# A change to a kernel

A Trainium2 kernel in raw Bass. Each change is traced through the code before it is run; then its result is given, and at the end why.

## The inputs

From the reference program:

~~~python
kernel_name = 'mk_macaron_d1_jaxref_r8_57b42b'
~~~

The reference program's inputs, by name, type and shape:

~~~text
L0_attn_x: float32 [32, 256, 128]
L0_attn_W_qk: float32 [128, 256]
L0_attn_b_qk: float32 [256]
L0_attn_W_v: float32 [128, 256]
L0_attn_b_v: float32 [256]
L0_attn_W_g: float32 [128, 256]
L0_attn_b_g: float32 [256]
L0_attn_W_o: float32 [256, 128]
L0_attn_b_o: float32 [128]
L0_ffn_Wfc_s: float32 [128, 512]
L0_ffn_bfc_s: float32 [512]
L0_ffn_Wproj_s: float32 [512, 128]
L0_ffn_bproj_s: float32 [128]
L0_ffn_Wr: float32 [128, 8]
L0_ffn_Wfc: float32 [8, 128, 512]
L0_ffn_bfc: float32 [8, 512]
L0_ffn_Wproj: float32 [8, 512, 128]
L0_ffn_bproj: float32 [8, 128]
~~~

## The kernel

This version passes the check below. Parts that the changes do not touch are left out, as marked.

~~~python
import math
from contextlib import ExitStack
import numpy as np
import concourse.bass as bass
from concourse import mybir
F32 = mybir.dt.float32
F32R = mybir.dt.float32r
U32 = mybir.dt.uint32
I32 = mybir.dt.int32
ALU = mybir.AluOpType
ACT = mybir.ActivationFunctionType
AX = mybir.AxisListType
ds = bass.ds
P = 128
SEQ = 256
TB = SEQ // P
HEADS, KD, VD = 16, 8, 16
VB = HEADS * VD
HID = 512
NE = 8
EX = NE + 1
JOB = 512
SUB = JOB // P
CH = HID // P
TOKENS = 32 * SEQ
SEQS = TOKENS // SEQ
BLOCKS = TOKENS // P
HALF = BLOCKS // 2
TILES = TOKENS // JOB
GRAIN = JOB // 2
MOST = TOKENS // 2 // GRAIN
PAIR_JOBS = NE // 2
HALF_JOBS = -(-(TOKENS // GRAIN + NE - 1) // 2)
ENTRIES = HALF_JOBS + PAIR_JOBS
JOBS = 2 * HALF_JOBS
LN_EPS = 1e-5
RMS_EPS = float(np.finfo(np.float32).eps)
DENOM_LO, DENOM_HI = 1.0, 50000.0
UP_RING, G_RING = 3, 8
PAIRS = HEADS // 2
QUADS, A_RING = HEADS // 4, 2
# ... lines 42 to 47 stand in the diff
CAUSAL = 3 * P
ROW = 2 * HID
C_ID, C_BEFORE, C_IOTA = 0, P, 2 * P
C_LOWER = C_IOTA + NE
C_FULL = C_LOWER + NE * NE
C_EVEN = C_FULL + MOST
C_ENTRY = C_EVEN + PAIR_JOBS
C_END = C_ENTRY + 2 * ENTRIES
def job_order():
    shared = [("shared", t) for t in range(TILES)]
    pairs, whole = ([[("routed", HALF_JOBS * half + k) for k in ks] for half in range(2)]
                    for ks in (range(PAIR_JOBS), range(PAIR_JOBS, HALF_JOBS)))
    routed_order = []
    for half in range(2):
        for i, pair in enumerate(pairs[half]):
            routed_order += [pair] + whole[half][3 * i:3 * i + 3]
        routed_order += whole[half][3 * PAIR_JOBS:]
    assert sorted(routed_order) == sorted(pairs[0] + whole[0] + pairs[1] + whole[1])
    jobs, routed_before, shared_before, sets_before = [], 0, 0, 0
    for layer in range(2):
        order = shared[:SHARED_FIRST[layer]] + routed_order + shared[SHARED_FIRST[layer]:]
        for at, (kind, k) in enumerate(order):
            routed = kind == "routed"
            pair = routed and k % HALF_JOBS < PAIR_JOBS
            sets = range(sets_before, sets_before + (2 if pair else 1 if routed else 0))
            entry = ENTRIES * (k // HALF_JOBS) + (2 * (k % HALF_JOBS) if pair else k % HALF_JOBS + PAIR_JOBS)
            jobs.append({"n": len(jobs), "layer": layer, "routed": routed, "k": k, "half": k // HALF_JOBS if routed else None,
                         "first": at == 0, "last": at == len(order) - 1, "ordinal": routed_before if routed else shared_before,
                         "pair": pair, "sets": sets, "entry": entry})
            routed_before += routed
            shared_before += not routed
            sets_before += len(sets)
    return jobs
def set_users(jobs):
    return {s: (job, i) for job in jobs for i, s in enumerate(job["sets"])}
def down_schedule(jobs):
    users, slots, last = set_users(jobs), {}, -1
    for s, (job, i) in sorted(users.items()):
        free = users[s - 2][0]["n"] + 2 if s >= 2 else 0
        at = min(max(job["n"], free, last + (i > 0)), job["n"] + 1)
        assert at >= free
        slots.setdefault(at, []).append(s)
        last = at
    return slots
def ffn_programs(nc, m):
    sb, pb, sem = m["placed"]("ffn", m["region"]), m["bank"], m["sem"]
    jobs = job_order()
    of_layer = [[job for job in jobs if job["layer"] == layer] for layer in range(2)]
    routed_jobs = [job for job in jobs if job["routed"]]
    users, down_slots = set_users(jobs), down_schedule(jobs)
    x, w_hi, w_lo, ident = m["x"], m["w_hi"], m["w_lo"], m["ident"][:]
    slot, gate, ring, wr, biases = m["slot"], m["gate"], m["ring"], m["wr"], m["biases"]
    eps, half_neg, euler, egap = m["eps"], m["half_neg"], m["euler"], m["egap"]
    xn = sb("xn", [P, BLOCKS, P])
    again = m["placed"]("ffn_again", m["region"])
    w_up = [again("w_up2", [P, 2, HID], F32R)]
    w_down = [sb("w_down0", [P, 2, HID], F32R), again("w_down1", [P, 2, HID], F32R)]
    w_up = [sb(f"w_up{i}", [P, 2, HID], F32R) for i in range(2)] + w_up
    big_even = m["placed"]("ffn_big", m["region"] + 4 * (BLOCKS * P + 6 * HID))("big0", [P, 3 * JOB])
    h = [sb(f"h{i}", [P, 2 * JOB]) for i in range(4)]
    const, ones = sb("const", [P, C_END]), sb("ones", [P, P])
    before = const[:, C_BEFORE:C_BEFORE + P]
    xf = [sb(f"xf{i}", [P, JOB]) for i in range(2)]
    xj = [sb(f"xj{i}", [P, SUB, P]) for i in range(2)]
    stats = [sb(f"stats{i}", [P, SUB, 6]) for i in range(2)]
    mv = [sb(f"mv{i}", [P, SUB, 2]) for i in range(2)]
    veps, rstd = sb("veps", [P, SUB]), [sb(f"rstd{i}", [P, SUB]) for i in range(2)]
    mv1, veps1, rstd1, shifted = sb("mv1", [P, HALF, 2]), *(sb(n, [P, HALF]) for n in ("veps1", "rstd1", "shifted"))
    logits = sb("logits", [P, HALF, NE])
    gap, egap1 = sb("gap", [P, BLOCKS]), sb("egap1", [P, BLOCKS])
    best = [sb(f"best{i}", [P, HALF]) for i in range(2)]
    number, total, counts = sb("number", [P, HALF]), sb("total", [P, NE]), sb("counts", [P, NE])
    parts_of, start, end = (sb(n, [P, 2, NE]) for n in ("parts_of", "start", "end"))
    first_slot, whole_slots, shift = (sb(n, [P, NE]) for n in ("first_slot", "whole_slots", "shift"))
    pairs, above = sb("pairs", [P, 2, NE, NE]), sb("above", [P, PAIR_JOBS])
    pad, over, slot_f = sb("pad", [P, 1]), sb("over", [P, ENTRIES]), sb("slot_f", [P, BLOCKS])
    expert, table = sb("expert", [P, ENTRIES]), sb("table", [P, 2 * ENTRIES], I32)
    x_hi, x_lo = sb("x_hi", [P, JOB], F32R), sb("x_lo", [P, JOB], F32R)
    h_hi = [sb(f"h_hi{i}", [P, 2 * JOB], F32R) for i in range(2)]
    h_lo = [sb(f"h_lo{i}", [P, 2 * JOB], F32R) for i in range(2)]
    bias_up = [sb(f"bias_up{i}", [P, CH]) for i in range(UP_SETS)]
    bias_down = [sb(f"bias_down{i}", [P, 1]) for i in range(2)]
    y_sb, y_rows = xf[0], sb("y_rows", [P, SUB, P])
    staging = m["placed"]("ffn_stage", m["region"] + 4 * BLOCKS * P)
    stage = [staging(f"stage{i}", [P, ROW])[:] for i in range(STAGES)]
    up_ps = [pb(i) for i in range(UP_RING)]
    y_ps, t_ps, b_ps = pb(3), pb(4), pb(5)
    turn_ps, r_ps = pb(6), pb(7)
    logits_ps, counts_ps, total_ps = r_ps[:, 0:HALF * NE], r_ps[0:BLOCKS, HALF * NE:HALF * NE + NE], r_ps[:, HALF * NE + NE:HALF * NE + 2 * NE]
    loaded_x = [sem(f"loaded_x{i}") for i in range(3)]
    loaded_small, loaded_const = sem("loaded_small"), sem("loaded_const")
    loaded_w = [sem(f"loaded_w{i}") for i in range(STAGES)]
    w_hi_done, w_lo_done = sem("w_hi_done"), sem("w_lo_done")
    cleared, stored, preset = [sem(f"cleared{i}") for i in range(2)], sem("stored"), sem("preset")
    var_eps1, rstd1_done, shift_done = sem("var_eps1"), sem("rstd1_done"), sem("shift_done")
    stats_step, var_eps, rstd_done, xn_done = sem("stats_step"), sem("var_eps"), sem("rstd_done"), sem("xn_done")
    xn_turned, xf_done, logits_done = sem("xn_turned"), sem("xf_done"), sem("logits_done")
    route, gap_done, egap_done, gate_step = sem("route"), sem("gap_done"), sem("egap_done"), sem("gate_step")
    counted, placed, totalled = sem("counted"), sem("placed"), sem("totalled")
    table_done, slots_done = sem("table_done"), sem("slots_done")
    x_loaded = [sem(f"x_loaded{i}") for i in range(2)]
    x_turned, x_hi_done, x_lo_done = sem("x_turned"), sem("x_hi_done"), sem("x_lo_done")
    m["x_turned"] = x_turned
    up_ready, down_ready = [sem(f"up_ready{i}") for i in range(UP_SETS)], sem("down_ready")
# ... lines 152 to 158 stand in the diff
        at = SUB * (job["k"] % HALF_JOBS)
# ... lines 160 to 167 stand in the diff
    def block_and_choice(k):
        return k // BLOCKS % 2 * HALF + k % BLOCKS // 2, k % 2
    def sync_const(sp):
        sp.dma_start(const[:], m["const_dram"]).then_inc(loaded_const, 16)
    def sync_load(sp):
        sp.dma_start(x[:, 0:2 * SUB, :], m["x_dram"][:, 0:2 * SUB, :]).then_inc(loaded_x[0], 16)
        sp.dma_start(ident, m["ident_dram"]).then_inc(loaded_small, 16)
        sync_const(sp)
        for dst, src in ((wr[:], m["wr_dram"]), (biases[:], m["bias_dram"])):
            sp.dma_start(dst, src).then_inc(loaded_small, 16)
        sp.dma_start(x[:, 2 * SUB:HALF, :], m["x_dram"][:, 2 * SUB:HALF, :]).then_inc(loaded_x[1], 16)
        sync_weights(sp, 0)
        sp.dma_start(x[:, HALF:, :], m["x_dram"][:, HALF:, :]).then_inc(loaded_x[2], 16)
        sync_clear(sp, 0)
        for e in range(1, STAGES):
            sync_weights(sp, e)
        sync_clear(sp, 1)
        for e in range(STAGES, EX):
            sync_weights(sp, e)
        sp.wait_ge(w_lo_done, EX)
    def sync_weights(sp, e):
        if e >= STAGES:
            sp.wait_ge(w_lo_done, e - STAGES + 1)
        up, down = m["w_dram"][e]
        sp.dma_start(stage[e % STAGES][:, 0:HID], up).then_inc(loaded_w[e % STAGES], 16)
        sp.dma_start(stage[e % STAGES][:, HID:].rearrange("p (c n) -> p c n", c=CH), down).then_inc(loaded_w[e % STAGES], 16)
    def sync_clear(sp, half):
        if half == 0:
            sp.wait_ge(preset, 2)
        for t in range(HALF_JOBS):
            sp.dma_start(m["x_slots"][half][:, SUB * t:SUB * (t + 1), :], y_rows[:]).then_inc(cleared[half], 16)
    def load_job(sp, job):
# ... lines 200 to 206 stand in the diff
        for at, s in enumerate(job["sets"]):
            e = sp.value_load(table[0:1, job["entry"] + at:job["entry"] + at + 1], min_val=1, max_val=NE)
# ... lines 209 to 216 stand in the diff
            sp.dma_start(bias_up[s % UP_SETS][:], biases[:, ds(e, 1), 0:CH].squeeze(1)).then_inc(up_ready[s % UP_SETS], 16)
    def sync_jobs(sp, layer):
        for job in of_layer[layer]:
            if job["routed"]:
                load_job(sp, job)
                place_up(sp, job)
    def sync_store(sp, half):
        for t in range(half * TILES // 2, (half + 1) * TILES // 2):
            sp.wait_ge(combined, gathers(1, half)[0] + 2 * SUB * (t - half * TILES // 2 + 1))
            sp.wait_ge(x_updated, TILES + t + 1)
            sp.dma_start(m["out_dram"][:, SUB * t:SUB * (t + 1), :], x[:, SUB * t:SUB * (t + 1), :]).then_inc(stored, 16)
    def sync_end(sp):
        sp.wait_ge(stored, 16 * TILES)
        for half in range(2):
            sp.wait_ge(cleared[half], 16 * HALF_JOBS)
        sp.wait_ge(y_stored, 16 * 2 * JOBS)
    def turn_rows(pe, layer, t):
        at = TILES * layer + t
        pe.wait_ge(xn_done, SUB * (at + 1))
        in_head = t < HALF_TILES
        back = 2 if in_head else 1
        if at >= back:
            pe.wait_ge(xf_done, at - back + 1)
        if t == HALF_TILES:
            pe.wait_ge(slots_done, 2 * layer + 1)
        bank = t_ps if in_head and t % 2 == 0 else turn_ps
        for j in range(SUB):
            last = pe.transpose(bank[:, j * P:(j + 1) * P], xn[:, SUB * t + j, :], ident)
        last.then_inc(xn_turned, 1)
    def score_rows(pe, layer, t):
        pe.wait_ge(xf_done, TILES * layer + t + 1)
        if t == HALF_TILES:
            pe.wait_ge(route, PLACE * 2 * layer + ROUTE + 3)
        for j in range(SUB):
            cols = slice((SUB * (t % HALF_TILES) + j) * NE, (SUB * (t % HALF_TILES) + j + 1) * NE)
            last = pe.matmul(logits_ps[:, cols], xf[t % 2 if t < HALF_TILES else 1][:, j * P:(j + 1) * P], wr[:], start=True, stop=True)
        last.then_inc(logits_done, 1)
    def count_rows(pe, q):
        chosen = chosen_of(q)
        pe.wait_ge(loaded_const, 16 * (q // 2 + 1))
        pe.wait_ge(route, PLACE * q + ROUTE)
        for e in range(NE):
            last = pe.matmul(counts_ps[:, e:e + 1], chosen[:, e, :], ones[:, 0:1], start=True, stop=True)
        last.then_inc(counted, 1)
    def place_rows(pe, q):
        chosen, ahead = chosen_of(q), ahead_of(q)
        pe.wait_ge(route, PLACE * q + ROUTE + 2)
        pe.matmul(total_ps, ones[0:BLOCKS, :], counts[0:BLOCKS, :], start=True, stop=True).then_inc(totalled, 1)
        pe.matmul(turn_ps, before, chosen.rearrange("p e c -> p (e c)"), start=True, stop=False)
        pe.matmul(turn_ps, ones[0:BLOCKS, :], ahead.rearrange("p e c -> p (e c)"), start=False, stop=True).then_inc(placed, 1)
    def tensor_route(pe, layer):
        if layer == 0:
            pe.wait_ge(loaded_small, 48)
        for t in range(HALF_TILES):
            turn_rows(pe, layer, t)
            if t:
                score_rows(pe, layer, t - 1)
        score_rows(pe, layer, HALF_TILES - 1)
        count_rows(pe, 2 * layer)
        place_rows(pe, 2 * layer)
    def tensor_between(pe, layer, i):
        t = HALF_TILES + i - TURN_AT
        if HALF_TILES <= t - 1 < TILES:
            score_rows(pe, layer, t - 1)
        if HALF_TILES <= t < TILES:
# ... lines 282 to 288 left out
    def tensor_jobs(pe, layer):
        def turn(job):
            if job["routed"]:
                pe.wait_ge(x_loaded[job["ordinal"] % 2], 16 * (job["ordinal"] // 2 + 1))
            else:
                pe.wait_ge(xn_done, SUB * (TILES * layer + job["k"] + 1))
# ... lines 295 to 297 left out
            last.then_inc(x_turned, 1)
# ... lines 299 to 345 left out
            pe.wait_ge(w_lo_done, 1)
        turn(mine[0])
        for i, job in enumerate(mine):
            up(job)
            if i + 1 < len(mine):
                turn(mine[i + 1])
            if i >= 2:
                back(mine[i - 2])
            if i >= 1:
                down(mine[i - 1])
            tensor_between(pe, layer, i)
        back(mine[-2])
        down(mine[-1])
        back(mine[-1])
    def take_turned(act, layer, t):
        at = TILES * layer + t
        act.wait_ge(xn_turned, at + 1)
        in_head = t < HALF_TILES
        back = 2 if in_head else 1
        if at >= back:
            act.wait_ge(logits_done, at - back + 1)
        act.activation(xf[t % 2 if in_head else 1][:], t_ps if in_head and t % 2 == 0 else turn_ps, ACT.Copy).then_inc(xf_done, 1)
    def round_weights(act, e):
        act.wait_ge(loaded_w[e % STAGES], 32 * (e // STAGES + 1))
        act.activation(w_hi[:, e, :], stage[e % STAGES], ACT.Copy).then_inc(w_hi_done, 1)
    def scalar_route(act, layer):
        if layer == 0:
            act.wait_ge(loaded_small, 48)
        for t in range(HALF_TILES):
            take_turned(act, layer, t)
            if layer == 0 and t == 3:
                round_weights(act, 0)
    def scalar_between(act, layer, i):
        t = HALF_TILES + i
        if t < TILES:
            act.wait_ge(shift_done, layer + 1)
            for j in range(SUB):
                n = SUB * t + j
                act.activation(xn[:, n, :], x[:, n, :], ACT.Identity, bias=shifted[:, n - HALF:n - HALF + 1],
                               scale=rstd1[:, n - HALF:n - HALF + 1]).then_inc(xn_done, 1)
        t = HALF_TILES + i - TURN_AT - 1
        if HALF_TILES <= t < TILES:
            take_turned(act, layer, t)
        if layer == 0 and 1 <= i - SPLIT_AT < EX:
            round_weights(act, i - SPLIT_AT)
    def scalar_jobs(act, layer):
        def take_x(job):
            n = job["n"]
            act.wait_ge(x_turned, n + 1)
            if n:
                act.wait_ge(up_done, CH * n)
            act.activation(x_hi[:], t_ps, ACT.Copy).then_inc(x_hi_done, 1)
        def place_down(s):
            job, at = users[s]
            act.wait_ge(table_done, 2 * layer + job["half"] + 1)
# ... lines 401 to 408 stand in the diff
            for i, part in enumerate((w_hi, w_lo)):
                act.activation(w_down[s % 2][:, i, :], part[:, ds(e, 1), HID:].squeeze(1), ACT.Copy)
            act.activation(bias_down[s % 2][:], biases[:, ds(e, 1), CH:CH + 1].squeeze(1), ACT.Copy).then_inc(down_ready, 1)
        def hidden(job):
            n = job["n"]
            bias = [bias_up[s % UP_SETS][:] for s in job["sets"]] or [biases[:, 0, 0:CH]]
            for c in range(CH):
                if c % 2 == 0 and n >= 2:
                    act.wait_ge(lo_done, 2 * n - 3 + c // 2)
                act.wait_ge(up_done, CH * n + c + 1)
                to = h[2 * (n % 2) + c // 2][:, (c % 2) * JOB:(c % 2 + 1) * JOB]
                for cols, added in zip(shares(job), bias):
                    last = act.activation(to[:, cols], up_ps[c % UP_RING][:, cols], ACT.Gelu_apprx_tanh, bias=added[:, c:c + 1])
                last.then_inc(gelu_done, 1)
                if c == 1:
                    for s in down_slots.get(n, ()):
                        if users[s][0]["layer"] == layer:
                            place_down(s)
        def take_y(job):
            n = job["n"]
            act.wait_ge(down_half, 2 * n + 2)
            if job["routed"]:
                act.wait_ge(down_ready, job["sets"][-1] + 1)
            if not job["first"]:
                act.wait_ge(y_turned, n)
            bias = [bias_down[s % 2][:] for s in job["sets"]] or [biases[:, 0, CH:CH + 1]]
            for cols, added in zip(shares(job), bias):
                last = act.activation(y_sb[:, cols], y_ps[:, cols], ACT.Identity, bias=added)
            last.then_inc(y_taken, 1)
        def take_rows(job):
            act.wait_ge(y_turned, job["n"] + 1)
            if job["ordinal"]:
                act.wait_ge(y_stored, 16 * job["ordinal"])
            else:
                for half in range(2):
                    act.wait_ge(cleared[half], 16 * HALF_JOBS)
            act.activation(y_rows[:].rearrange("p j c -> p (j c)"), b_ps, ACT.Copy).then_inc(rows_done, 1)
            act.wait_ge(rows_done, job["ordinal"] + 1)
            act.dma_start(rows_of(m["y_slots"], job), y_rows[:]).then_inc(y_stored, 16)
        mine = of_layer[layer]
        take_x(mine[0])
        for i, job in enumerate(mine):
            if i >= 2:
                take_y(mine[i - 2])
            hidden(job)
            if i + 1 < len(mine):
                take_x(mine[i + 1])
            if i >= 2 and mine[i - 2]["routed"]:
                take_rows(mine[i - 2])
            scalar_between(act, layer, i)
        take_y(mine[-2])
        for s in down_slots.get(mine[-1]["n"] + 1, ()):
            if users[s][0]["layer"] == layer:
                place_down(s)
        if mine[-2]["routed"]:
# ... lines 464 to 480 left out
    def ahead_of(q):
        return third(q, 1)[0:BLOCKS, :].rearrange("p (e c) -> p e c", e=NE)
    def row_stats(dve, layer, t):
        at, scaled = TILES * layer + t, HALF_TILES * layer + t
        if layer == 0:
            dve.wait_ge(loaded_x[0 if t < 2 else 1 if t < HALF_TILES else 2], 16)
        if t < HALF_TILES and scaled >= 2:
# ... lines 488 to 491 left out
        for j in range(SUB):
            to = mv[t % 2][:, j, :] if t < HALF_TILES else mv1[:, SUB * (t - HALF_TILES) + j, :]
# ... lines 494 to 497 left out
    def vector_between(dve, layer, i, routing):
        if layer == 0 and 2 <= i - SPLIT_AT < EX + 1:
            split_weights(dve, i - SPLIT_AT - 1)
        for _ in range(ROUTING_STEPS.get(i, 0)):
            next(routing, None)
    def choose_and_place(dve, q):
        layer, half = q // 2, q % 2
# ... lines 505 to 513 left out
        if half:
            if layer:
                dve.wait_ge(combined, gathers(layer, 0)[0])
# ... lines 517 to 520 left out
        dve.wait_ge(logits_done, TILES * layer + HALF_TILES * (half + 1))
# ... lines 522 to 548 left out
        dve.tensor_copy(counts[0:BLOCKS, :], counts_ps).then_inc(route, 1)
        spread = [BLOCKS, NE, BLOCKS]
        dve.tensor_tensor(ahead, counts_ps.unsqueeze(2).to_broadcast(spread), before[0:BLOCKS, 0:BLOCKS].unsqueeze(1).to_broadcast(spread),
# ... lines 552 to 622 left out
        by_column = [P, NE, BLOCKS]
# ... lines 624 to 641 left out
        dve.tensor_copy(slot[:, half * BLOCKS:(half + 1) * BLOCKS], slot_f[:]).then_inc(slots_done, 1)
    def vector_route(dve, layer):
        for t in range(HALF_TILES):
# ... lines 645 to 649 left out
        normalise(dve, layer, HALF_TILES - 1)
        middle = HALF_TILES + 6
        for t in range(HALF_TILES, middle):
            row_stats(dve, layer, t)
        for step, _ in enumerate(choose_and_place(dve, 2 * layer)):
            if step == ROUTE:
                for t in range(middle, TILES):
# ... lines 657 to 659 left out
    def normalise(dve, layer, t):
        dve.wait_ge(rstd_done, HALF_TILES * layer + t + 1)
# ... lines 662 to 673 left out
    def combine(dve, k):
        n, choice = block_and_choice(k)
        dve.wait_ge(gathered[k % G_RING], 16 * (k // G_RING + 1))
        dve.wait_ge(x_updated, counted_here["updates"])
        if choice:
            dve.wait_ge(combined, k)
        dve.scalar_tensor_tensor(x[:, n, :], ring[:, k % G_RING, :], gate[:, choice, n:n + 1], x[:, n, :],
                                 ALU.mult, ALU.add).then_inc(combined, 1)
        counted_here["combined"] = k + 1
    def vector_jobs(dve, layer, meanwhile):
# ... lines 684 to 691 left out
            if n:
                dve.wait_ge(down_half, 2 * n - 1 + s)
            dve.tensor_copy(h_hi[s][:], buf[:]).then_inc(hi_done, 1)
            dve.wait_ge(hi_done, 2 * n + s + 1)
            dve.tensor_tensor(h_lo[s][:], buf[:], h_hi[s][:].bitcast(F32), ALU.subtract).then_inc(lo_done, 1)
        def update(job):
            t = job["k"]
            dve.wait_ge(y_turned, job["n"] + 1)
            if counted_here["combined"]:
                dve.wait_ge(combined, counted_here["combined"])
            rows = x[:, SUB * t:SUB * (t + 1), :].rearrange("p j c -> p (j c)")
            dve.scalar_tensor_tensor(rows, b_ps, 0.5, rows, ALU.mult, ALU.add).then_inc(x_updated, 1)
            counted_here["updates"] += 1
        mine, routing = of_layer[layer], choose_and_place(dve, 2 * layer + 1)
        split_x(mine[0])
        for i, job in enumerate(mine):
            if i + 1 < len(mine):
                split_x(mine[i + 1])
            if i >= 2 and not mine[i - 2]["routed"]:
                update(mine[i - 2])
            split_h(job, 0)
            split_h(job, 1)
            vector_between(dve, layer, i, routing)
            meanwhile(i)
        for job in mine[-2:]:
            if not job["routed"]:
                update(job)
    def row_scale(pool, layer, t):
        at, scaled = TILES * layer + t, HALF_TILES * layer + t
        pool.wait_ge(stats_step, STATS * (at + 1))
        if scaled:
            pool.wait_ge(rstd_done, scaled)
        pool.tensor_tensor(veps[:], mv[t % 2][:, :, 1], eps[:], ALU.add).then_inc(var_eps, 1)
        pool.wait_ge(var_eps, scaled + 1)
        if at >= 2:
            pool.wait_ge(xn_done, SUB * (at - 1))
        pool.tensor_tensor(rstd[t % 2][:], veps[:], half_neg[:], ALU.pow).then_inc(rstd_done, 1)
    def pool_route(pool, layer):
        if layer == 0:
            pool.wait_ge(preset, 1)
        for t in range(HALF_TILES):
            row_scale(pool, layer, t)
        pool.wait_ge(stats_step, STATS * TILES * (layer + 1))
        if layer:
            pool.wait_ge(xn_done, SUB * TILES * layer)
        pool.tensor_tensor(veps1[:], mv1[:, :, 1], eps[:, 0:1].to_broadcast([P, HALF]), ALU.add).then_inc(var_eps1, 1)
        pool.wait_ge(var_eps1, layer + 1)
        pool.tensor_tensor(rstd1[:], veps1[:], half_neg[:, 0:1].to_broadcast([P, HALF]), ALU.pow).then_inc(rstd1_done, 1)
    def slots_of(half, k):
        col = half * BLOCKS + (k % 2) * HALF + k // 2
        return bass.IndirectOffsetOnAxis(ap=slot[:, col:col + 1], axis=0)
    def pool_scatter(pool, q):
        layer, half = q // 2, q % 2
        pool.wait_ge(slots_done, q + 1)
        pool.wait_ge(xn_done, SUB * (TILES * layer + HALF_TILES * (half + 1)))
# ... lines 747 to 754 stand in the diff
    def pool_gather(pool, k):
        layer, half = k // (2 * BLOCKS), k // BLOCKS % 2
        pool.wait_ge(y_stored, 16 * (JOBS * layer + HALF_JOBS * (half + 1)))
        if k >= G_RING:
            pool.wait_ge(combined, k - G_RING + 1)
        pool.indirect_dma_start(ring[:, k % G_RING, :], None, m["y_slot_rows"][half], slots_of(half, k % BLOCKS))\
            .then_inc(gathered[k % G_RING], 16)
    return {"sync_const": sync_const, "sync_load": sync_load, "sync_jobs": sync_jobs, "sync_store": sync_store, "sync_end": sync_end,
            "tensor_route": tensor_route, "tensor_jobs": tensor_jobs, "scalar_route": scalar_route, "scalar_jobs": scalar_jobs,
            "vector_preset": vector_preset, "vector_route": vector_route, "vector_gates": vector_gates, "combine": combine,
            "vector_jobs": vector_jobs, "pool_route": pool_route, "pool_scatter": pool_scatter, "pool_gather": pool_gather,
            "gathers": gathers}
def retention_programs(nc, m):
    sb, pb = m["placed"]("ret", m["region"]), m["bank"]
    def sem(n):
        return m["sem"]("ret_" + n)
    seqs = SEQS
    x, ident = m["x"], m["ident"][:]
    parts = sb("parts", [P, 2, 2, SEQ], F32R)
    x_hi = [sb(f"x_hi{i}", [P, SEQ], F32R) for i in range(2)]
    x_lo = [sb(f"x_lo{i}", [P, SEQ], F32R) for i in range(2)]
    v = [sb(f"v{i}", [P, TB, PAIRS, 3, VD]) for i in range(2)]
    r_turned = sb("r_turned", [P, TB * VB])
    mask = sb("mask", [P, 2 * P])
    decay = sb("decay", [P, 2, SEQ])
    wqk_hi = sb("wqk_hi", [P, 2 * P], F32R)
    wqk_lo = sb("wqk_lo", [P, 2 * P], F32R)
    wvg_hi = sb("wvg_hi", [P, 2 * VB], F32R)
    wvg_lo = sb("wvg_lo", [P, 2 * VB], F32R)
    wo = sb("wo", [P, VB // P, P])
    bvg = sb("bvg", [P, 2 * VB])
    bo = sb("bo", [P, P])
    f = sb("f", [P, 2, SEQ])
    sums = sb("sums", [P, SEQ])
    bqk = sb("bqk", [P, 2])
    pick = sb("pick", [P, 32 + QUADS - 1])
    eps = sb("eps", [P, TB])
    half_neg = sb("half_neg", [P, TB])
    power = sb("power", [P, TB * HEADS])
    w_qk, w_vg = sums, f[:].rearrange("p k t -> p (k t)")
    xn = sb("xn", [P, TB, P])
    carrier = sb("carrier", [P, 1])
    stats = sb("stats", [P, TB, 6])
    mv = sb("mv", [P, TB, 2])
    veps = sb("veps", [P, TB])
    rstd = sb("rstd", [P, TB])
    qk = [sb(f"qk{i}", [P, QUADS, 2, SEQ], F32R) for i in range(2)]
    gates = [sb(f"gates{i}", [P, TB, VB]) for i in range(3)]
    masked = [sb(f"masked{i}", [P, 4, CAUSAL]) for i in range(QUADS)]
    absed = [sb(f"absed{i}", [P, 4, CAUSAL]) for i in range(A_RING)]
    r_sb = [sb(f"r_sb{i}", [P, TB * VB]) for i in range(2)]
    square = sb("square", [P, TB * VB])
    denom = sb("denom", [P, TB * HEADS])
    ssum = sb("ssum", [P, TB * HEADS])
    gated_t = square
# ... lines 810 to 812 left out
    loaded = sem("loaded")
    split_hi, split_lo, preset = sem("split_hi"), sem("split_lo"), sem("preset")
    stats_step, var_eps, rstd_done, xn_done = sem("stats_step"), sem("var_eps"), sem("rstd_done"), sem("xn_done")
    bias_added = sem("bias_added")
    xn_turned, x_hi_done, x_lo_done = sem("xn_turned"), sem("x_hi_done"), sem("x_lo_done")
    qk_projected, v_projected, g_projected = sem("qk_projected"), sem("v_projected"), sem("g_projected")
    f_done, hi_done, lo_done = sem("f_done"), sem("hi_done"), sem("lo_done")
    qk_spread, qk_loaded = sem("qk_spread"), sem("qk_loaded")
    v_done, g_done = sem("v_done"), sem("g_done")
    scored, mask_done, off_done, mixed = sem("scored"), sem("mask_done"), sem("off_done"), sem("mixed")
    abs_done, summed = sem("abs_done"), sem("summed")
    sums_taken, sums_turned = sem("sums_taken"), sem("sums_turned")
    r_evicted, r_back, r_taken, square_done = sem("r_evicted"), sem("r_back"), sem("r_taken"), sem("square_done")
    norm_step, root_done, r_gated, norm_applied = sem("norm_step"), sem("root_done"), sem("r_gated"), sem("norm_applied")
    gated_turned, gated_t_done, out_done, x_updated = sem("gated_turned"), sem("gated_t_done"), sem("out_done"), sem("x_updated")
    jobs_over = 16 * JOBS
# ... lines 829 to 835 left out
    def sync_load(sp):
        sp.wait_ge(m["x_turned"], TILES + JOBS)
# ... lines 838 to 842 left out
    def sync(sp):
        def spread(b, par):
            sp.wait_ge(lo_done, b + 1)
            if not first(b):
                sp.wait_ge(qk_loaded, 16 * b)
            for copy in range(4):
                src = parts[:].bitcast(F32).rearrange("p k h t -> p (k h) t")
                of_q, of_k = copy // 2, 2 + copy % 2
                sp.dma_start(m["qk_copies"][:, copy], src[:, of_q:of_k + 1:of_k - of_q, :]).then_inc(qk_spread, 16)
            sp.wait_ge(qk_spread, 64 * (b + 1))
            if after(b, 1):
                sp.wait_ge(scored, QUADS * (b - 1))
            sp.dma_start(qk[par][:].bitcast(F32).rearrange("p g k t -> p g (k t)"), m["qk_rows"]).then_inc(qk_loaded, 16)
        for b in range(seqs):
            spread(b, b % 2)
# ... lines 858 to 1309 left out
def build(nc, x, const, mask, decay, w_qk, b_qk, w_vg, b_vg, w_o, b_o, wfc_s, wproj_s, wr, wfc, wproj, biases,
          x_slots, y_slots, qk_copies, out):
    ctx = ExitStack()
    with ctx:
        def sb(n, shape, dt=F32):
            return ctx.enter_context(nc.sbuf_tensor(n, shape, dt))
        def sem(n):
            return ctx.enter_context(nc.semaphore(n))
# ... lines 1318 to 1320 left out
        def placed(prefix, start):
            at = [start]
            def allocate(n, shape, dt=F32):
                t = nc.alloc_sbuf_tensor_at(f"{prefix}_{n}", shape, dt, offset=at[0])
# ... lines 1325 to 1328 left out
        m = {
            "sem": sem, "bank": bank, "placed": placed,
            "y_stored": sem("y_stored"), "gathered": [sem(f"gathered{i}") for i in range(G_RING)],
            "x": sb("x", [P, BLOCKS, P]),
            "w_hi": sb("w_hi", [P, EX, ROW], F32R), "w_lo": sb("w_lo", [P, EX, ROW], F32R),
            "ident": sb("ident", [P, P]), "wr": sb("wr", [P, NE]), "biases": sb("biases", [P, EX, CH + 1]),
            "slot": sb("slot", [P, 2 * BLOCKS], U32), "gate": sb("gate", [P, 2, BLOCKS]), "ring": sb("ring", [P, G_RING, P]),
            "eps": sb("eps", [P, SUB]), "half_neg": sb("half_neg", [P, SUB]), "euler": sb("euler", [P, BLOCKS]),
            "egap": sb("egap", [P, BLOCKS]),
# ... lines 1338 to 1340 left out
                      + [(wfc[e], wproj[e].rearrange("(c p) n -> p c n", p=P)) for e in range(NE)],
            "x_slot_rows": x_slots, "x_slots": [a.rearrange("(n p) c -> p n c", p=P) for a in x_slots],
            "y_slot_rows": y_slots, "y_slots": [a.rearrange("(n p) c -> p n c", p=P) for a in y_slots],
            "mask_dram": mask, "decay_dram": decay,
            "qk_copies": qk_copies.rearrange("(r c) (k t) -> r c k t", c=4, k=2), "qk_rows": qk_copies.rearrange("(g p) n -> p g n", p=P),
            "w_qk_dram": w_qk, "b_qk_dram": b_qk, "w_vg_dram": w_vg, "b_vg_dram": b_vg,
            "w_o_dram": w_o.rearrange("(k p) n -> p k n", p=P), "b_o_dram": b_o,
        }
        m["region"] = nc.sbuf_base
        ffn, ret = ffn_programs(nc, m), retention_programs(nc, m)
        gathers, block = ffn["gathers"], ctx.enter_context(nc.Block())
        def spread(ks, i, start, each):
            return ks[max(0, (i - start) * each):max(0, (i - start + 1) * each)]
        @block.sync
        def _(sp):
            ffn["sync_load"](sp)
            ffn["sync_jobs"](sp, 0)
            ret["sync_load"](sp)
            ret["sync"](sp)
            sp.wait_ge(ret["x_updated"], SEQS)
            ffn["sync_const"](sp)
            ffn["sync_jobs"](sp, 1)
            ffn["sync_store"](sp, 0)
            ffn["sync_store"](sp, 1)
            ffn["sync_end"](sp)
        @block.tensor
        def _(pe):
            ffn["tensor_route"](pe, 0)
            ffn["tensor_jobs"](pe, 0)
            ret["tensor"](pe)
            ffn["tensor_route"](pe, 1)
            ffn["tensor_jobs"](pe, 1)
        @block.scalar
        def _(act):
            ffn["scalar_route"](act, 0)
            ffn["scalar_jobs"](act, 0)
            ret["scalar_prepare"](act)
            ret["scalar"](act)
            ffn["scalar_route"](act, 1)
            ffn["scalar_jobs"](act, 1)
        @block.vector
        def _(dve):
            def in_jobs(layer):
                first_gather = TILES + HALF_JOBS + 4
                last_gather = TILES + JOBS + 3
                def meanwhile(i):
                    i += TILES - SHARED_FIRST[layer]
                    if i == first_gather:
                        ffn["vector_gates"](dve, 2 * layer)
                        ffn["vector_gates"](dve, 2 * layer + 1)
                    for k in spread(gathers(layer, 0), i, first_gather, 4):
                        ffn["combine"](dve, k)
                    if layer == 1:
                        for k in spread(gathers(1, 1), i, last_gather, 5):
                            ffn["combine"](dve, k)
# ... lines 1396 to 1403 stand in the diff
            ffn["vector_jobs"](dve, 0, in_jobs(0))
            ret["vector_prepare"](dve)
            ret["vector"](dve, in_retention)
            ffn["vector_route"](dve, 1)
            ffn["vector_jobs"](dve, 1, in_jobs(1))
            for k in remaining:
                ffn["combine"](dve, k)
# ... lines 1411 to 1417 stand in the diff
            ffn["pool_scatter"](pool, 1)
            for k in gathers(0, 0):
                ffn["pool_gather"](pool, k)
            for k in gathers(0, 1)[:4]:
                ffn["pool_gather"](pool, k)
            ret["gpsimd"](pool, in_retention)
            ffn["pool_route"](pool, 1)
            ffn["pool_scatter"](pool, 2)
            ffn["pool_scatter"](pool, 3)
            for half in range(2):
                for k in gathers(1, half):
                    ffn["pool_gather"](pool, k)
def causal_mask():
    tri = np.triu(np.ones((P, P)))
    return np.concatenate([tri, tri], axis=1).astype(np.float32)
def decay_factors():
    gamma = (1.0 - 2.0 ** (-5.0 - np.arange(HEADS)))[:, None]
    at = np.arange(SEQ)[None, :]
    scale = np.sqrt((1.0 - gamma ** (at + 1)) / (1.0 - gamma))
    both = np.stack([gamma ** (at - P) / scale, gamma ** (P - at)], axis=1)
    return np.repeat(both, KD, axis=0).reshape(P, 2 * SEQ).astype(np.float32)
def constants():
    c = np.zeros((P, C_END), np.float32)
    c[:, C_ID:C_ID + P] = np.eye(P)
    c[:, C_BEFORE:C_BEFORE + P] = np.triu(np.ones((P, P)), 1)
    c[:, C_IOTA:C_IOTA + NE] = np.arange(NE) - NE
    c[:, C_LOWER:C_LOWER + NE * NE] = np.tril(np.ones((NE, NE)), -1).reshape(-1)
    c[:, C_FULL:C_FULL + MOST] = GRAIN * np.arange(MOST)
    c[:, C_EVEN:C_EVEN + PAIR_JOBS] = 2 * np.arange(PAIR_JOBS)
    grains = np.arange(2 * PAIR_JOBS)
    entry = np.full((ENTRIES, 2), 1e6)
    entry[:2 * PAIR_JOBS, 0] = grains
    entry[:, 1] = np.concatenate([grains // 2, np.arange(PAIR_JOBS, HALF_JOBS)])
    c[:, C_ENTRY:C_ENTRY + 2 * ENTRIES] = entry.reshape(-1)
    return c
def kernel(L0_attn_x, L0_attn_W_qk, L0_attn_b_qk, L0_attn_W_v, L0_attn_b_v, L0_attn_W_g, L0_attn_b_g,
           L0_attn_W_o, L0_attn_b_o, L0_ffn_Wfc_s, L0_ffn_bfc_s, L0_ffn_Wproj_s, L0_ffn_bproj_s, L0_ffn_Wr,
           L0_ffn_Wfc, L0_ffn_bfc, L0_ffn_Wproj, L0_ffn_bproj):
    import concourse.bacc as bacc
    from concourse.bass_utils import run_bass_kernel_spmd
    shape = np.shape(L0_attn_x)
    arrays = {
        "x": np.reshape(L0_attn_x, (-1, P)),
        "const": constants(),
        "mask": causal_mask(),
        "decay": decay_factors(),
        "w_qk": L0_attn_W_qk,
        "b_qk": np.reshape(L0_attn_b_qk, (2, P)).T,
        "w_vg": np.concatenate([L0_attn_W_v, L0_attn_W_g], axis=1),
        "b_vg": np.concatenate([L0_attn_b_v, L0_attn_b_g]),
        "w_o": L0_attn_W_o,
        "b_o": L0_attn_b_o,
        "wfc_s": L0_ffn_Wfc_s,
        "wproj_s": L0_ffn_Wproj_s,
        "wr": L0_ffn_Wr,
        "wfc": L0_ffn_Wfc,
# ... lines 1474 to 1491 left out
~~~

## The check

Each version is built for the chip and then run in the instruction-level simulator with its race detector on. The run must end, and the outputs must be finite and agree with the reference within bounds. A version can fail by a data race, a semaphore race, a deadlock, NaN or inf, wrong values, a read of memory that it has not written, or a refusal by the build. The simulator fills memory that was never written with NaN and refuses most reads of bytes that still belong to an earlier tile.

## Change 1, to the kernel above

~~~diff
--- before.py
+++ after.py
@@ -42,6 +42,7 @@
 ROUTE, PLACE = 12, 42
 HALF_TILES = TILES // 2
 UP_SETS, STAGES = 3, 3
+IN_FLIGHT = 4
 TURN_AT, SPLIT_AT, COUNT_AT, PLACE_AT = 1, 1, 12, 14
 ROUTING_STEPS = {10: 6, 11: 8, 13: 1, 15: 12, 16: 12, 17: 12}
 SHARED_FIRST = (16, 13)
@@ -152,7 +153,8 @@
     up_done, gelu_done, hi_done, lo_done = sem("up_done"), sem("gelu_done"), sem("hi_done"), sem("lo_done")
     down_half, y_taken, y_turned = sem("down_half"), sem("y_taken"), sem("y_turned")
     rows_done, y_stored, x_updated = sem("rows_done"), m["y_stored"], sem("x_updated")
-    scattered, gathered, combined = [sem(f"scattered{i}") for i in range(2)], m["gathered"], sem("combined")
+    scattered = [[sem(f"scattered{i}_{j}") for j in range(IN_FLIGHT)] for i in range(2)]
+    gathered, combined = m["gathered"], sem("combined")
     STATS = 2 * SUB
     counted_here = {"updates": 0, "combined": 0}
     def rows_of(dram, job):
@@ -160,8 +162,12 @@
         return dram[job["half"]][:, at:at + SUB, :]
     def up_weights_at(s):
         return 48 * (s // UP_SETS + 1)
-    def norms_over(layer):
-        return {"scattered": 16 * BLOCKS * (layer + 1), "turned": JOBS * layer + TILES * layer + HALF_TILES}
+    def wait_scattered(engine, layer, half):
+        for landed in scattered[half]:
+            engine.wait_ge(landed, 16 * BLOCKS * (layer + 1) // IN_FLIGHT)
+    def wait_first_rows(engine, layer):
+        wait_scattered(engine, layer, 0)
+        engine.wait_ge(x_turned, JOBS * layer + TILES * layer + HALF_TILES)
     def gathers(layer, half):
         first = BLOCKS * (2 * layer + half)
         return range(first, first + BLOCKS)
@@ -200,7 +206,7 @@
         ordinal = job["ordinal"]
         if ordinal >= 2:
             sp.wait_ge(x_turned, routed_jobs[ordinal - 2]["n"] + 1)
-        sp.wait_ge(scattered[job["half"]], 16 * BLOCKS * (job["layer"] + 1))
+        wait_scattered(sp, job["layer"], job["half"])
         sp.dma_start(xj[ordinal % 2][:], rows_of(m["x_slots"], job)).then_inc(x_loaded[ordinal % 2], 16)
     def place_up(sp, job):
         sp.wait_ge(table_done, 2 * job["layer"] + job["half"] + 1)
@@ -209,8 +215,7 @@
             if s >= UP_SETS:
                 sp.wait_ge(gelu_done, CH * (users[s - UP_SETS][0]["n"] + 1))
             if s % UP_SETS == 2:
-                sp.wait_ge(scattered[0], norms_over(job["layer"])["scattered"])
-                sp.wait_ge(x_turned, norms_over(job["layer"])["turned"])
+                wait_first_rows(sp, job["layer"])
             for i, part in enumerate((w_hi, w_lo)):
                 sp.dma_start(w_up[s % UP_SETS][:, i, :].bitcast(F32), part[:, ds(e, 1), 0:HID].squeeze(1).bitcast(F32))\
                   .then_inc(up_ready[s % UP_SETS], 16)
@@ -401,8 +406,7 @@
             if layer == 0:
                 act.wait_ge(w_lo_done, EX)
             if s % 2:
-                act.wait_ge(scattered[0], norms_over(layer)["scattered"])
-                act.wait_ge(x_turned, norms_over(layer)["turned"])
+                wait_first_rows(act, layer)
             e = act.value_load(table[0:1, job["entry"] + at:job["entry"] + at + 1], min_val=1, max_val=NE)
             if s >= 2:
                 act.wait_ge(y_taken, users[s - 2][0]["n"] + 1)
@@ -747,8 +751,10 @@
         if layer == 0:
             pool.wait_ge(cleared[half], 16 * HALF_JOBS)
         for k in range(BLOCKS):
+            if k >= IN_FLIGHT:
+                pool.wait_ge(scattered[half][k % IN_FLIGHT], 16 * (BLOCKS * layer // IN_FLIGHT + k // IN_FLIGHT))
             pool.indirect_dma_start(m["x_slot_rows"][half], slots_of(half, k), xn[:, half * HALF + k // 2, :], None)\
-                .then_inc(scattered[half], 16)
+                .then_inc(scattered[half][k % IN_FLIGHT], 16)
         rows = slice(half * HALF, (half + 1) * HALF)
         pool.wait_ge(gap_done, q + 1)
         pool.tensor_tensor(egap[:, rows], euler[:, rows], gap[:, rows], ALU.pow).then_inc(egap_done, 1)
@@ -1396,8 +1402,9 @@
                             remaining.remove(k)
                 return meanwhile
             def in_retention(b, p):
-                for k in spread(gathers(0, 1), 2 * b + p - 1, 0, 2) if p in (1, 2) else ():
-                    ffn["combine"](dve, k)
+                if p in (1, 3, 5):
+                    for k in gathers(0, 1)[3 * b + p // 2:3 * b + p // 2 + 1]:
+                        ffn["combine"](dve, k)
             remaining = list(gathers(1, 1))
             ffn["vector_preset"](dve)
             ffn["vector_route"](dve, 0)
@@ -1411,7 +1418,7 @@
         @block.gpsimd
         def _(pool):
             def in_retention(b, place):
-                for k in gathers(0, 1)[4 * (b + 1) + place:4 * (b + 1) + (4 if place == 2 else place + 1)]:
+                for k in gathers(0, 1)[3 * b + 4 + place:3 * b + 5 + place]:
                     ffn["pool_gather"](pool, k)
             ffn["pool_route"](pool, 0)
             ffn["pool_scatter"](pool, 0)
~~~

### Trace

1. The diff in order.
   - `IN_FLIGHT = 4` is a new constant.
   - `scattered` becomes two lists of four semaphores (eight in place of two).
   - `norms_over` goes. `wait_scattered` and `wait_first_rows` take its place.
   - `load_job`, `place_up` and `place_down` wait through these helpers.
   - `pool_scatter` waits before each scatter from k = 4 on, and increments `scattered[half][k % 4]`.
   - DVE `in_retention` combines one index of `gathers(0, 1)` at p = 1, 3, 5, where it combined two at p = 1, 2.
   - Pool `in_retention` gathers one index per place, at `3 * b + 4 + place`.

2. Constants: TOKENS = 8192, BLOCKS = 64, HALF = 32, TILES = 16, SEQS = 32, HALF_JOBS = 20, JOBS = 40. The eight semaphores get distinct names `scattered{i}_{j}`. The growth is six against 256 in hardware. The printed FFN and retention lists are far below that, so space is not a concern.

3. Do the scatter counts agree? In layer 0, k = 0..3 issue freely on semaphores 0..3. At k = 4 the wait is `16 * (0 + 1)` = 16 on semaphore 0, which is exactly scatter 0. At k = 33 the wait is 16 * 8 = 128 on semaphore 1, where k = 1, 5, ..., 29 are eight DMAs. At k = 63 it is 16 * 15 = 240 on semaphore 3, with fifteen earlier DMAs. Each semaphore ends at 256. In layer 1 the base is `64 * 1 // 4` = 16, so k = 4 waits for 16 * 17 = 272 and k = 63 for 16 * 31 = 496; the end is 512. The counts are exact.

4. Can a wait be met by the wrong DMA? The Trainium skill's page on DMA warns that two DMAs in flight on one semaphore can fill each other's count. Here the next DMA on a semaphore is issued only after the previous one's full 16, so within a layer one is in flight per semaphore. The first four of layer 1 have no wait of their own. The last four of layer 0 are covered otherwise: `load_job` on SP waits all four semaphores at 256, the load feeds the routed jobs, those feed `y_stored`, and `pool_gather` waits for `y_stored` before Pool reaches layer 1. That chain orders the new increments after the old completions.

5. Do consumers wait for the whole half? `wait_scattered` loops over four semaphores with `16 * 64 * (layer + 1) // 4` = 256 and 512, matching step 3. `wait_first_rows` keeps the `x_turned` value 40 * layer + 16 * layer + 8, the same expression as `"turned"`. SP and ACT both keep the pair of waits before writing the overlaid `w_up` and `w_down` buffers, so the protection of `xn` is not lost.

6. Can the new Pool waits close a cycle? They depend only on DMAs that Pool has already issued, and these wait on nothing once issued. After the loop come `gap_done` and `egap` as before. Pool is delayed but never made dependent on an engine that awaits it within the loop.

7. Could a remaining use of `norms_over` or of `scattered[half]` as a single semaphore break the build? All printed uses are converted. Hidden lines cannot be judged, and no printed line shows a stale use.

8. Does Pool gather every index once? Before retention it takes indices 0..3. At b = 0, places 0, 1, 2 give 4, 5, 6; b = 1 gives 7, 8, 9; b = 10 gives 34, 35, 36; b = 19 gives 61, 62, 63; from b = 20 the slices are empty. The old slice, with place 2 taking the last two of four, fits exactly three places, 0 to 2. Coverage is complete and has no repeats.

9. Does DVE combine every index once and in order? `p // 2` gives 0, 1, 2. At b = 0 the indices are 0, 1, 2; b = 10 gives 30, 31, 32; b = 20 gives 60, 61, 62; b = 21 with p = 1 gives 63, and the rest are empty. This needs calls with p = 3 and p = 5 and with b up to 21. The callers are left out. There are 32 sequences and PAIRS = 8, and the old guard `if p in (1, 2) else ()` shows that other values of p arrive. A p that ran only to 3 would lose indices and hang, which is a residual risk that no printed line establishes.

10. Ring of eight: can gather and combine deadlock? DVE at b, p = 1 needs index 3b, gathered at b - 2, place 2; p = 3 needs b - 1, place 0; p = 5 needs b - 1, place 1. The pre-issued four supply the start. Pool at b, place 0 waits for combine index 3b - 4 (DVE b - 2, p = 5), place 1 for 3b - 3 (b - 1, p = 1) and place 2 for 3b - 2 (b - 1, p = 3). Every dependence points to an earlier sequence. The last is slightly later inside b - 1 than before, but still not in the same sequence.

11. Semaphores of `combine`: absolute k = 64 + index. Index 1 is k = 65, a second choice, and waits `combined >= 65`, all earlier combines. `gathered[k % 8]` at k = 127 waits 16 * 16 = 256, and sixteen gathers used that semaphore. Slot reuse waits for `combined >= k - 7`, the full earlier use.

12. Does spreading to b = 21 collide with retention's use of `x`? Index i touches block 32 + i // 2. Sequence s owns blocks 2s and 2s + 1, so s = 16 needs indices 0..3, done at b = 1. Sequence 21 needs up to 23, done at b = 7. Sequence 31 needs 60..63, done at b = 21, ten sequences before its turn. At b = 21 DVE writes block 63 while sequences near 21 use blocks 42 to 45. The regions are disjoint. The read side in retention is hidden, but many semaphore waits of the intervening sequences stand between.

13. End of retention: all 64 combines of half 1 are done before the DVE starts layer 1, and `combined` is 128. `choose_and_place` waits for `gathers(1, 0)[0]` = 128 before its half-1 work, which agrees. Layer 1 overwrites of `slot`, `gate` and `y_slots` come after those combines.

14. Weighing: scatter counts, consumer totals, gather and combine coverage and ring order all close. The riskiest new access is the late combine into `x` during retention, closed by the index arithmetic of step 12. The remaining doubt is whether the hidden callers deliver p = 5 and b up to 21. The forecast is that the version passes.

Verdict before the run: it passes the check (chance of passing: 85 in 100).

### Result

The version passed the check. It also gave the right result on a Trainium2 chip.

## Why change 1 passed

A near version failed with a semaphore race:

~~~text
SemaphoreRace: Pool (I-27208) waits for semaphore $160 scattered0 >= 16, which can be met by Pool (I-27196) (incremented it to 16) and also by Pool (I-27205) (incremented it to 64): on hardware the wait may pass after either.
~~~

From that version to this one (the hunks that bear on the fault; 3 others are left out):

~~~diff
--- before.py
+++ after.py
@@ -154,5 +154,6 @@
     down_half, y_taken, y_turned = sem("down_half"), sem("y_taken"), sem("y_turned")
     rows_done, y_stored, x_updated = sem("rows_done"), m["y_stored"], sem("x_updated")
-    scattered, gathered, combined = [sem(f"scattered{i}") for i in range(2)], m["gathered"], sem("combined")
+    scattered = [[sem(f"scattered{i}_{j}") for j in range(IN_FLIGHT)] for i in range(2)]
+    gathered, combined = m["gathered"], sem("combined")
     STATS = 2 * SUB
     counted_here = {"updates": 0, "combined": 0}
@@ -162,6 +163,10 @@
     def up_weights_at(s):
         return 48 * (s // UP_SETS + 1)
-    def norms_over(layer):
-        return {"scattered": 16 * BLOCKS * (layer + 1), "turned": JOBS * layer + TILES * layer + HALF_TILES}
+    def wait_scattered(engine, layer, half):
+        for landed in scattered[half]:
+            engine.wait_ge(landed, 16 * BLOCKS * (layer + 1) // IN_FLIGHT)
+    def wait_first_rows(engine, layer):
+        wait_scattered(engine, layer, 0)
+        engine.wait_ge(x_turned, JOBS * layer + TILES * layer + HALF_TILES)
     def gathers(layer, half):
         first = BLOCKS * (2 * layer + half)
@@ -750,7 +753,7 @@
         for k in range(BLOCKS):
             if k >= IN_FLIGHT:
-                pool.wait_ge(scattered[half], 16 * (BLOCKS * layer + k - IN_FLIGHT + 1))
+                pool.wait_ge(scattered[half][k % IN_FLIGHT], 16 * (BLOCKS * layer // IN_FLIGHT + k // IN_FLIGHT))
             pool.indirect_dma_start(m["x_slot_rows"][half], slots_of(half, k), xn[:, half * HALF + k // 2, :], None)\
-                .then_inc(scattered[half], 16)
+                .then_inc(scattered[half][k % IN_FLIGHT], 16)
         rows = slice(half * HALF, (half + 1) * HALF)
         pool.wait_ge(gap_done, q + 1)
~~~

The easiest place to break is `pool_scatter`, which now waits part-way through its own DMAs. The near version waited there with `pool.wait_ge(scattered[half], 16 * (BLOCKS * layer + k - IN_FLIGHT + 1))` on one semaphore per half. At layer 0, k = 4, that asks for 16 while scatters 0 to 3 may all be in flight. The message says this: the wait for `scattered0 >= 16` can be met by I-27196 (to 16) or by I-27205 (to 64), likely scatters 0 and 3.

The deciding rule is the message's own, and the Trainium skill's DMA page agrees: DMAs in flight on one semaphore can fill each other's count, so where a wait asks for only part of what unordered DMAs in flight will add, each in-flight slot needs its own.

This version indexes `scattered[half][k % IN_FLIGHT]`. Scatter k waits for `16 * (BLOCKS * layer // IN_FLIGHT + k // IN_FLIGHT)`, exactly the total of all earlier scatters on that semaphore, so only the latest of them can complete it. Consumers here then wait on all four: `for landed in scattered[half]` does so at 256 for layer 0 and 512 for layer 1.

The kernel before the change was safe with one semaphore per half because its printed waits asked only for the whole total, 1024 or 2048. Between layers, `load_job`, the routed jobs and `y_stored` order the old completions before the new scatters.

The trace in hindsight. The forecast was right. Step 4 decided it, with the exact counts of step 3 and the consumer totals of step 5; recounted, 16, 128, 240, 272, 496, 256 and 512 all hold. The gather and combine indices of steps 8 to 12 also recount correctly. Step 9 rested on callers that are left out: it left open whether p reaches 5 and b reaches 21. The completed, correct run settles that doubt, since lost combines would leave later `combined` waits unmet. Step 7 could not see the hidden lines; the build settles that no stale use breaks it. Step 12 also leaned on retention's hidden accesses to `x`, where the race detector found nothing and the chip result was right.

To carry over. When a change adds waits between DMAs that share a semaphore, check whether several can be in flight at a partial count. If they are split over several semaphores, recount each total across layers and check that every consumer that needs all of the DMAs waits for all of them.
